# Order of the input transposes and the gate/up work in the self-attention loop of a Perceiver block kernel

A Trainium2 kernel in Tile, reviewed for correctness before it was run.

## The reference

~~~python
import numpy as np
import jax
import jax.numpy as jnp
def _softmax(x, axis=-1):
    return jax.nn.softmax(x, axis=axis)
def _gelu(x):
    return jax.nn.gelu(x, approximate=True)
def _silu(x):
    return jax.nn.silu(x)
def _sigmoid(x):
    return jax.nn.sigmoid(x)
def _layernorm(x, axis=-1, eps=1e-05):
    m = jnp.mean(x, axis=axis, keepdims=True)
    v = jnp.var(x, axis=axis, keepdims=True)
    return (x - m) / jnp.sqrt(v + eps)
def _scatter_add(tgt, idx, src, axis=0):
    return tgt.at[idx].add(src)
def _segment_sum(src, seg, n):
    return jax.ops.segment_sum(src, seg, n)
kernel_name = 'mk_perceiver_d1_seqx_r4_2cb2ee'
def setup_inputs(seed: int=0):
    np.random.seed(seed)
    _w = jnp.asarray
    def _rec_inputs():
        import jax
        import jax.numpy as jnp
        _rk = jax.random.key(seed)
        x = 7.22e-05 + 1 * jax.random.normal(jax.random.fold_in(_rk, 1), (16, 64, 1024), jnp.float32)
        _lenS = 64 - jax.random.randint(jax.random.fold_in(_rk, 7), (16,), 0, max(1, 64 // 4) + 1, jnp.int32)
        _lenS2 = 1024 - jax.random.randint(jax.random.fold_in(_rk, 8), (16,), 0, max(1, 1024 // 4) + 1, jnp.int32)
        _ctx_4096P = jax.random.normal(jax.random.fold_in(_rk, 11), (16, 16, 1024), jnp.float32)
        _ctx_4096c = jax.random.dirichlet(jax.random.fold_in(_rk, 511), 0.3 * jnp.ones((16,), jnp.float32), (16, 1024))
        _ctx_4096t = jnp.einsum('bsk,bkd->bsd', _ctx_4096c, _ctx_4096P)
        _ctx_4096t = _ctx_4096t * jax.lax.rsqrt(jnp.mean(jnp.square(_ctx_4096t)) + 1e-12) * 0.953939
        ctx_4096 = 4.13588e-05 + 0.999923 * (_ctx_4096t + 0.3 * jax.random.normal(jax.random.fold_in(_rk, 611), (16, 1024, 1024), jnp.float32))
        return (x, ctx_4096)
    x, ctx_4096 = _rec_inputs()
    def _L0_xattn_setup():
        import jax, jax.numpy as jnp
        import numpy as np
        DIM = 1024
        NUM_HEADS = 32
        NUM_KV_HEADS = 8
        HEAD_DIM = DIM // NUM_HEADS
        KV_DIM = DIM // (NUM_HEADS // NUM_KV_HEADS)
        B, S = (1, 512)
        key = jax.random.key(seed)
        ks = jax.random.split(key, 7)
        w_scale = DIM ** (-0.5)
        return {'query': jax.random.normal(ks[0], (B, S, DIM), jnp.float32), 'key': jax.random.normal(ks[1], (B, S, DIM), jnp.float32), 'value': jax.random.normal(ks[2], (B, S, DIM), jnp.float32), 'Wq': jax.random.normal(ks[3], (DIM, DIM), jnp.float32) * w_scale, 'Wk': jax.random.normal(ks[4], (DIM, KV_DIM), jnp.float32) * w_scale, 'Wv': jax.random.normal(ks[5], (DIM, KV_DIM), jnp.float32) * w_scale, 'Wo': jax.random.normal(ks[6], (DIM, DIM), jnp.float32) * w_scale}
    _L0_xattn_all = _L0_xattn_setup()
    _L0_xattn_in = {k: v for k, v in _L0_xattn_all.items() if k in ('Wq', 'Wk', 'Wv', 'Wo')}
    del _L0_xattn_all
    def _L0_attn_setup():
        import jax, jax.numpy as jnp
        import numpy as np
        EMBED = 1024
        H = 32
        KV = 8
        D = EMBED // H
        REP = H // KV
        def _rope(t, cos, sin):
            t = t.reshape(*t.shape[:-1], 2, D // 2)
            t1, t2 = (t[..., 0, :], t[..., 1, :])
            return jnp.concatenate([t1 * cos - t2 * sin, t1 * sin + t2 * cos], axis=-1)
        key = jax.random.key(seed)
        ks = jax.random.split(key, 7)
        B, S = (1, 512)
        x = jax.random.normal(ks[0], (B, S, EMBED), dtype=jnp.float32)
        wq = jax.random.normal(ks[1], (EMBED, EMBED), dtype=jnp.float32) * 0.02
        bq = jax.random.normal(ks[2], (EMBED,), dtype=jnp.float32) * 0.02
        wk = jax.random.normal(ks[3], (EMBED, KV * D), dtype=jnp.float32) * 0.02
        bk = jax.random.normal(ks[4], (KV * D,), dtype=jnp.float32) * 0.02
        wv = jax.random.normal(ks[5], (EMBED, KV * D), dtype=jnp.float32) * 0.02
        bv = jax.random.normal(ks[6], (KV * D,), dtype=jnp.float32) * 0.02
        return {'x': x, 'wq': wq, 'bq': bq, 'wk': wk, 'bk': bk, 'wv': wv, 'bv': bv}
    _L0_attn_all = _L0_attn_setup()
    _L0_attn_in = {k: v for k, v in _L0_attn_all.items() if k in ('wq', 'bq', 'wk', 'bk', 'wv', 'bv')}
    del _L0_attn_all
    def _L0_ffn_setup():
        import jax, jax.numpy as jnp
        import numpy as np
        import math
        SQRT7 = math.sqrt(7.0)
        EPS = 1e-05
        def int4_quant(x):
            beta = jnp.mean(jnp.abs(x), axis=-1, keepdims=True)
            x_q = jnp.clip(jnp.round(x * SQRT7 / (beta + EPS)), -8, 7)
            return x_q * (beta * SQRT7) / SQRT7
        def int8_quant(x):
            gamma = jnp.max(jnp.abs(x), axis=-1, keepdims=True)
            x_q = jnp.clip(jnp.round(x * 127.0 / (gamma + EPS)), -128, 127)
            return x_q * gamma / 127.0
        def bitlinear(x, w, scale):
            w_mean = jnp.mean(jnp.abs(w))
            w_q = jnp.clip(jnp.round(w / (w_mean + EPS)), -1.0, 1.0)
            w_eff = w_q * w_mean * scale
            return jnp.einsum('...i,oi->...o', x, w_eff)
        key = jax.random.key(seed)
        ks = jax.random.split(key, 4)
        H, I = (1024, 2752)
        B, S = (2, 512)
        x = jax.random.normal(ks[0], (B, S, H), dtype=jnp.float32)
        w_gate = jax.random.uniform(ks[1], (I, H), jnp.float32, -1.0, 1.0) / np.sqrt(H)
        w_up = jax.random.uniform(ks[2], (I, H), jnp.float32, -1.0, 1.0) / np.sqrt(H)
        w_down = jax.random.uniform(ks[3], (H, I), jnp.float32, -1.0, 1.0) / np.sqrt(I)
        ones = jnp.ones((1,), jnp.float32)
        return {'x': x, 'w_gate': w_gate, 'w_up': w_up, 'w_down': w_down, 's_gate': ones, 's_up': ones, 's_down': ones}
    _L0_ffn_all = _L0_ffn_setup()
    _L0_ffn_in = {k: v for k, v in _L0_ffn_all.items() if k in ('w_gate', 'w_up', 'w_down', 's_gate', 's_up', 's_down')}
    del _L0_ffn_all
    return {'x': x, 'ctx_4096': ctx_4096, 'L0_xattn_Wq': _L0_xattn_in['Wq'], 'L0_xattn_Wk': _L0_xattn_in['Wk'], 'L0_xattn_Wv': _L0_xattn_in['Wv'], 'L0_xattn_Wo': _L0_xattn_in['Wo'], 'L0_attn_wq': _L0_attn_in['wq'], 'L0_attn_bq': _L0_attn_in['bq'], 'L0_attn_wk': _L0_attn_in['wk'], 'L0_attn_bk': _L0_attn_in['bk'], 'L0_attn_wv': _L0_attn_in['wv'], 'L0_attn_bv': _L0_attn_in['bv'], 'L0_ffn_w_gate': _L0_ffn_in['w_gate'], 'L0_ffn_w_up': _L0_ffn_in['w_up'], 'L0_ffn_w_down': _L0_ffn_in['w_down'], 'L0_ffn_s_gate': _L0_ffn_in['s_gate'], 'L0_ffn_s_up': _L0_ffn_in['s_up'], 'L0_ffn_s_down': _L0_ffn_in['s_down']}
def reference(x, ctx_4096, L0_xattn_Wq, L0_xattn_Wk, L0_xattn_Wv, L0_xattn_Wo, L0_attn_wq, L0_attn_bq, L0_attn_wk, L0_attn_bk, L0_attn_wv, L0_attn_bv, L0_ffn_w_gate, L0_ffn_w_up, L0_ffn_w_down, L0_ffn_s_gate, L0_ffn_s_up, L0_ffn_s_down):
    import jax
    import jax.numpy as jnp
    def _L0_xattn_ref(query, key, value, Wq, Wk, Wv, Wo):
        import jax, jax.numpy as jnp
        import numpy as np
        DIM = 1024
        NUM_HEADS = 32
        NUM_KV_HEADS = 8
        HEAD_DIM = DIM // NUM_HEADS
        KV_DIM = DIM // (NUM_HEADS // NUM_KV_HEADS)
        B, S = (1, 512)
        b, sq, _ = query.shape
        _, sk, _ = key.shape
        rep = NUM_HEADS // NUM_KV_HEADS
        q = (query @ Wq).reshape(b, sq, NUM_HEADS, HEAD_DIM).transpose(0, 2, 1, 3)
        k = (key @ Wk).reshape(b, sk, NUM_KV_HEADS, HEAD_DIM).transpose(0, 2, 1, 3)
        v = (value @ Wv).reshape(b, sk, NUM_KV_HEADS, HEAD_DIM).transpose(0, 2, 1, 3)
        k = jnp.repeat(k, rep, axis=1)
        v = jnp.repeat(v, rep, axis=1)
        scale = HEAD_DIM ** (-0.5)
        scores = jnp.einsum('bhqd,bhkd->bhqk', q, k) * scale
        probs = jax.nn.softmax(scores, axis=-1)
        out = jnp.einsum('bhqk,bhkd->bhqd', probs, v)
        out = out.transpose(0, 2, 1, 3).reshape(b, sq, DIM)
        return out @ Wo
    def _L0_attn_ref(x, wq, bq, wk, bk, wv, bv):
        import jax, jax.numpy as jnp
        import numpy as np
        EMBED = 1024
        H = 32
        KV = 8
        D = EMBED // H
        REP = H // KV
        def _rope(t, cos, sin):
            t = t.reshape(*t.shape[:-1], 2, D // 2)
            t1, t2 = (t[..., 0, :], t[..., 1, :])
            return jnp.concatenate([t1 * cos - t2 * sin, t1 * sin + t2 * cos], axis=-1)
        B, S, E = x.shape
        xq = (x @ wq + bq).reshape(B, S, H, D)
        xk = (x @ wk + bk).reshape(B, S, KV, D)
        xv = (x @ wv + bv).reshape(B, S, KV, D)
        inv_freq = 1.0 / 10000.0 ** (jnp.arange(0, D, 2, dtype=jnp.float32) / D)
        ang = jnp.arange(S, dtype=jnp.float32)[:, None] * inv_freq[None, :]
        cos, sin = (jnp.cos(ang)[:, None, :], jnp.sin(ang)[:, None, :])
        q = _rope(xq, cos, sin)
        k = _rope(xk, cos, sin)
        k = jnp.repeat(k, REP, axis=2)
        v = jnp.repeat(xv, REP, axis=2)
        scores = jnp.einsum('bqhd,bkhd->bhqk', q, k) / jnp.sqrt(jnp.float32(D))
        probs = jax.nn.softmax(scores.astype(jnp.float32), axis=-1)
        out = jnp.einsum('bhqk,bkhd->bqhd', probs, v).reshape(B, S, E)
        return out
    def _L0_ffn_ref(x, w_gate, w_up, w_down, s_gate, s_up, s_down):
        import jax, jax.numpy as jnp
        import numpy as np
        import math
        SQRT7 = math.sqrt(7.0)
        EPS = 1e-05
        def int4_quant(x):
            beta = jnp.mean(jnp.abs(x), axis=-1, keepdims=True)
            x_q = jnp.clip(jnp.round(x * SQRT7 / (beta + EPS)), -8, 7)
            return x_q * (beta * SQRT7) / SQRT7
        def int8_quant(x):
            gamma = jnp.max(jnp.abs(x), axis=-1, keepdims=True)
            x_q = jnp.clip(jnp.round(x * 127.0 / (gamma + EPS)), -128, 127)
            return x_q * gamma / 127.0
        def bitlinear(x, w, scale):
            w_mean = jnp.mean(jnp.abs(w))
            w_q = jnp.clip(jnp.round(w / (w_mean + EPS)), -1.0, 1.0)
            w_eff = w_q * w_mean * scale
            return jnp.einsum('...i,oi->...o', x, w_eff)
        xq = int4_quant(x)
        gate = bitlinear(xq, w_gate, s_gate)
        up = bitlinear(xq, w_up, s_up)
        gate = jnp.square(jax.nn.relu(gate))
        inter = int8_quant(up * gate)
        return bitlinear(inter, w_down, s_down)
    x = x + _L0_xattn_ref(_layernorm(x, axis=-1), ctx_4096, ctx_4096, L0_xattn_Wq, L0_xattn_Wk, L0_xattn_Wv, L0_xattn_Wo)
    x = x + _L0_attn_ref(_layernorm(x, axis=-1), L0_attn_wq, L0_attn_bq, L0_attn_wk, L0_attn_bk, L0_attn_wv, L0_attn_bv)
    x = x + _L0_ffn_ref(_layernorm(x, axis=-1), L0_ffn_w_gate, L0_ffn_w_up, L0_ffn_w_down, L0_ffn_s_gate, L0_ffn_s_up, L0_ffn_s_down)
    return x
_drawn_inputs = setup_inputs
def setup_inputs(seed=0):
    import zlib
    import numpy as np
    out = dict(_drawn_inputs(seed))
    spreads = {}
    factors = {'L0_attn_bq': 3.548, 'L0_attn_bk': 4.228}
    for name, (base, spread) in spreads.items():
        noise = np.random.default_rng([zlib.crc32(name.encode()), seed]).standard_normal(out[name].shape)
        drawn = base * np.exp(spread * noise) if base else spread * noise
        out[name] = jnp.asarray(drawn.astype(out[name].dtype))
    for name, factor in factors.items():
        out[name] = (out[name] * factor).astype(out[name].dtype)
    return out
~~~

## The kernel before

This version produced NaN or inf:

~~~text
NonfiniteError: the PE array's copy of I-8551's weights has 31 nan elements, 0.189208984375%
~~~

~~~python
import math
from contextlib import ExitStack
import numpy as np
import concourse.bass as bass
import concourse.tile as tile
from concourse import bass_isa, mybir
from concourse.masks import make_identity
from concourse._compat import with_exitstack
F32 = mybir.dt.float32
BF = mybir.dt.bfloat16
F8 = mybir.dt.float8e4
AF = mybir.ActivationFunctionType
ALU = mybir.AluOpType
AX = mybir.AxisListType
PSUM = bass.MemoryType.PSUM
DRAM = bass.MemoryType.DRAM
P = 128
DIM = 1024
B = 16
NQ = 64
NK = 1024
NT = B * NQ // P
KC = DIM // P
HD = 32
KVD = 256
INTER = 2752
NCH = 8
CW = INTER // NCH
NIC = (INTER + P - 1) // P
LAST = INTER - (NIC - 1) * P
NW = INTER * DIM
EPS = 1e-5
SCALE = HD ** -0.5
SQRT7 = math.sqrt(7.0)
MAGIC = 12582912.0
ARENA = 166.75
@with_exitstack
def kernel_body(
    ctx: ExitStack,
    tc: tile.TileContext,
    x: bass.AP,
    ctxT: bass.AP,
    wq: bass.AP,
    wkv: bass.AP,
    wo: bass.AP,
    wq2: bass.AP,
    wkv2: bass.AP,
    bq: bass.AP,
    bk: bass.AP,
    bv: bass.AP,
    wg: bass.AP,
    wu: bass.AP,
    wd: bass.AP,
    sg: bass.AP,
    su: bass.AP,
    sd: bass.AP,
    rope: bass.AP,
    out: bass.AP,
):
    nc = tc.nc
    const = ctx.enter_context(tc.tile_pool(name="const", bufs=1))
    small = ctx.enter_context(tc.tile_pool(name="small", bufs=6))
    xpool = ctx.enter_context(tc.tile_pool(name="x", bufs=1))
    arenap = ctx.enter_context(tc.tile_pool(name="arena", bufs=1))
    ps_t = ctx.enter_context(tc.tile_pool(name="ps_t", bufs=2, space=PSUM))
    ps_m = ctx.enter_context(tc.tile_pool(name="ps_m", bufs=2, space=PSUM))
    ps_w = ctx.enter_context(tc.tile_pool(name="ps_w", bufs=1, space=PSUM))
    def t_tile(shape, dtype, name):
        return ps_t.tile(shape, dtype, tag="t", name=name)
    def m_tile(name):
        return ps_m.tile([P, 512], F32, tag="m", name=name)
    arena = arenap.tile([P, int(ARENA * 256)], F32, name="arena")
    def place(kb, shape, dtype=F32):
        first, n = round(kb * 256), math.prod(shape) * mybir.dt.size(dtype)
        a = arena[:, first : first + (n + 3) // 4]
        if dtype != F32:
            a = a.bitcast(dtype)
        a = a[:, : math.prod(shape)]
        if len(shape) > 1:
            names = [f"a{i}" for i in range(len(shape))]
            sizes = dict(zip(names[1:], shape[1:]))
            a = a.rearrange(f"p ({' '.join(names)}) -> p {' '.join(names)}", **sizes)
        return a
    class Ring:
        def __init__(self, *kbs):
            self.kbs, self.n = kbs, 0
        def next(self, shape, dtype=F32):
            kb = self.kbs[self.n % len(self.kbs)]
            self.n += 1
            return place(kb, shape, dtype)
    ident = const.tile([P, P], F32, name="ident")
    make_identity(nc, ident)
    ident_b = const.tile([P, P], BF, name="ident_b")
    nc.vector.tensor_copy(ident_b, ident)
    neg_half = const.tile([P, 1], F32, name="neg_half")
    nc.gpsimd.memset(neg_half, -0.5)
    ones = const.tile([P, HD], F32, name="ones")
    nc.vector.memset(ones, 1.0)
    pick = const.tile([P, 2, HD], F32, name="pick")
    nc.vector.memset(pick, 0.0)
    for g in range(2):
        nc.vector.memset(pick[:, g, g : g + 1], 1.0)
    minus = const.tile([P, P], BF, name="minus")
    nc.vector.memset(minus, -1.0)
    parts = []
    for i in range(2):
        pt = const.tile([P, 2, 4, HD], BF, name=f"parts{i}")
        nc.gpsimd.memset(pt, 0.0)
        parts.append(pt)
    bq_sb = const.tile([P, 8], F32, name="bq_sb")
    bk_sb = const.tile([P, 2], F32, name="bk_sb")
    asum = const.tile([P, 3, NCH], F32, name="asum")
    tot = const.tile([P, 3], F32, name="tot")
    wmean = const.tile([P, 3], F32, name="wmean")
    thr = const.tile([P, 3], F32, name="thr")
    nthr = const.tile([P, 3], F32, name="nthr")
    wscale = const.tile([P, 3], F32, name="wscale")
    beta = const.tile([P, NT], F32, name="beta")
    cgate = const.tile([P, NT], F32, name="cgate")
    cup = const.tile([P, NT], F32, name="cup")
    for i, s in enumerate((sg, su, sd)):
        nc.scalar.dma_start(wscale[:, i : i + 1], s.to_broadcast([P, 1]))
    dram = ctx.enter_context(tc.tile_pool(name="dram", bufs=1, space=DRAM))
    ternary = [
        [dram.tile([P, INTER], F8, name=f"ternary{m}_{c}") for c in range(NCH)] for m in range(2)
    ]
    ternary_d = dram.tile([NCH, P, INTER], F8, name="ternary2")
    ternary.append([ternary_d[c] for c in range(NCH)])
    xs = []
    for t in range(NT):
        xt = xpool.tile([P, DIM], F32, tag=f"x{t}", name=f"x{t}")
        nc.sync.dma_start(xt, x[bass.ts(t, P), :])
        xs.append(xt)
    def layernorm(dst, src, name):
        stats = small.tile([P, 2, 6], F32, tag="stats", name=f"st_{name}")
        for i in range(2):
            nc.vector.bn_stats(stats[:, i, :], src[:, bass.ts(i, 512)])
        mv = small.tile([P, 2], F32, tag="mv", name=f"mv_{name}")
        nc.vector.bn_aggr(mv, stats.rearrange("p a b -> p (a b)"))
        ve = small.tile([P, 1], F32, tag="ve", name=f"ve_{name}")
        nc.vector.tensor_scalar_add(ve, mv[:, 1:2], EPS)
        rstd = small.tile([P, 1], F32, tag="rstd", name=f"rs_{name}")
        nc.gpsimd.tensor_tensor(rstd, ve, neg_half, ALU.pow)
        nc.vector.tensor_scalar(dst, src, mv[:, 0:1], rstd, ALU.subtract, ALU.mult)
    qa = [place(16 * g, [B * 4 * NQ]) for g in range(2)]
    queries = [a.rearrange("p (b r q) -> p b r q", r=4, q=NQ) for a in qa]
    outputs = [a.rearrange("p (t r b q) -> p t r b q", r=4, b=2, q=NQ) for a in qa]
    kv_ring = Ring(32, 40, 48, 56)
    stream = Ring(64, 80)
    p_ring = Ring(112, 120, 128)
    acc_ring = Ring(136, 140)
    ws_at, low_at, ternary_at = 144, 154.75, 157.4375
    sh_ring = Ring(160.25, 161.25)
    rs_ring = Ring(162.25, 163.25)
    aside_ring = Ring(164.25, 165.25)
    def load(src):
        st = stream.next([KC, 512])
        nc.sync.dma_start(st, src)
        return st
    def matmul_steps(out, lhsT, rhs, done):
        made = []
        def piece(first):
            if first:
                made.append(out())
            for k in range(0, 4) if first else range(4, KC):
                nc.tensor.matmul(
                    made[0], lhsT=lhsT(k), rhs=rhs(k), start=(k == 0), stop=(k == KC - 1)
                )
            if not first:
                done(made[0])
        return [lambda: piece(True), lambda: piece(False)]
    wqs = [load(wq[g]) for g in range(2)]
    wkvs = place(96, [KC, 512])
    nc.scalar.dma_start(wkvs, wkv)
    nc.scalar.dma_start(bq_sb, bq)
    nc.scalar.dma_start(bk_sb, bk)
    def transposed(dst, xn, name, tile, engines):
        for i in range(2):
            tp = tile(f"{name}_{i}")
            tp = tp.rearrange("p (k q) -> p k q", k=4)
            for k in range(4):
                nc.tensor.transpose(tp[:, k, :], xn[:, bass.ts(i * 4 + k, P)], ident)
            if engines[i] == "act":
                nc.scalar.copy(dst[i], tp)
            else:
                nc.vector.tensor_copy(dst[i], tp)
    def tt_tile(name):
        return t_tile([P, 512], F32, name)
    def norm_transposed(half):
        xT = [kv_ring.next([4, 512]) for i in range(2)]
        for tl in range(4):
            t = half * 4 + tl
            xn = p_ring.next([DIM])
            layernorm(xn, xs[t], f"n1_{t}")
            cols = bass.ts(tl, P)
            transposed([a[:, :, cols] for a in xT], xn, f"n1p_{t}", tt_tile, ("act", "dve"))
        return xT
    def query(half, g, r, xT):
        dst = queries[g][:, half * 8 : half * 8 + 8, r, :]
        return matmul_steps(
            lambda: m_tile(f"q_{half}_{g}_{r}"),
            lambda k: wqs[g][:, k, bass.ts(r, P)],
            lambda k: xT[k // 4][:, k % 4, :],
            lambda ps: nc.scalar.mul(dst, ps.rearrange("p (b q) -> p b q", q=NQ), SCALE),
        )
    ctx_halves = {}
    def load_context(b, h):
        ctx_halves[b, h] = load(ctxT[b, h])
    def project(b):
        kT = kv_ring.next([2, NK])
        v = kv_ring.next([8, KVD])
        key_steps, value_steps = [], []
        def keys(h, g):
            return matmul_steps(
                lambda: m_tile(f"k_{b}_{h}_{g}"),
                lambda k: wkvs[:, k, bass.ts(g, P)],
                lambda k: ctx_halves[b, h][:, k, :],
                lambda ps: nc.scalar.copy(kT[:, g, bass.ts(h, 512)], ps),
            )
        def values(h, kt):
            ps = m_tile(f"v_{b}_{h}_{kt}")
            for k in range(KC):
                nc.tensor.matmul(
                    ps[:, :KVD],
                    lhsT=ctx_halves[b, h][:, k, bass.ts(kt, P)],
                    rhs=wkvs[:, k, KVD:],
                    start=(k == 0),
                    stop=(k == KC - 1),
                )
            nc.scalar.copy(v[:, h * 4 + kt, :], ps[:, :KVD])
        for h in range(2):
            key_steps.append(keys(h, 0) + keys(h, 1))
            value_steps.append([lambda h=h, kt=kt: values(h, kt) for kt in range(4)])
        return kT, v, key_steps, value_steps
    wd_flat = wd.rearrange("i h -> (i h)").rearrange("(c p f) -> c p f", c=NCH, p=P)
    slices = [(m, c) for m in range(3) for c in range(NCH)]
    loaded = []
    def weight_source(m, c):
        return wd_flat[c] if m == 2 else (wg, wu)[m][c].rearrange("p k o -> p (k o)")
    def load_slice(i):
        if i < 2 * len(slices):
            m, c = slices[i % len(slices)]
            st = place(ws_at, [INTER])
            nc.sync.dma_start(st, weight_source(m, c))
            loaded.append((i, m, c, st))
    def treat_slice():
        if not loaded:
            return
        i, m, c, st = loaded.pop()
        if i < len(slices):
            nc.vector.tensor_reduce(
                asum[:, m, c : c + 1], st, AX.X, ALU.add, apply_absolute_value=True
            )
        else:
            low = place(low_at, [INTER], F8)
            nc.vector.tensor_scalar(low, st, nthr[:, m : m + 1], None, ALU.is_lt, saturate=False)
            q = place(ternary_at, [INTER], F8)
            nc.vector.scalar_tensor_tensor(
                q, st, thr[:, m : m + 1], low, ALU.is_gt, ALU.subtract, saturate=False
            )
            nc.sync.dma_start(ternary[m][c], q)
        if i + 1 != len(slices):
            load_slice(i + 1)
    def thresholds():
        nc.vector.tensor_reduce(tot, asum, AX.X, ALU.add)
        nc.gpsimd.partition_all_reduce(wmean, tot, P, bass_isa.ReduceOp.add)
    def thresholds_end():
        nc.vector.tensor_scalar_mul(wmean, wmean, 1.0 / NW)
        nc.vector.tensor_scalar(thr, wmean, EPS, 0.5, ALU.add, ALU.mult)
        nc.vector.tensor_scalar_mul(nthr, thr, -1.0)
        nc.vector.tensor_tensor(wscale, wscale, wmean, ALU.mult)
        load_slice(len(slices))
    def in_parts(to, m):
        rest = small.tile([P, 32], F32, tag="rest")
        rest = rest[:, : math.prod(m.shape[1:])].rearrange("p (a b) -> p a b", b=m.shape[2])
        nc.vector.tensor_copy(to[:, :, :, 0], m)
        nc.vector.tensor_tensor(rest, m, to[:, :, :, 0], ALU.subtract)
        nc.vector.tensor_copy(to[:, :, :, 1], rest)
        nc.vector.tensor_tensor(to[:, :, :, 2], rest, to[:, :, :, 1], ALU.subtract)
    aside = [None, None]
    class Unit:
        def __init__(self, n, kT, v):
            self.n, self.b, self.g, self.kT, self.v = n, n // 2, n % 2, kT, v
            self.top = small.tile([P, 2, 2, 4], F32, tag="top8", name=f"top_{n}")
            self.pts = []
        def columns(self, first, n):
            return slice(self.b * 256 + first, self.b * 256 + first + n)
        def by_query(self, i):
            rp, h = i // 2, i % 2
            w = ps_w.tile([P, 4, 512], F32, tag="w", name=f"s_{self.n}_{i}")
            for jj in range(4):
                rows = bass.ts(jj, HD)
                nc.tensor.matmul(
                    w[:, jj, :],
                    lhsT=qa[self.g][rows, self.columns(rp * P, P)],
                    rhs=self.kT[rows, self.g, bass.ts(h, 512)],
                    start=True,
                    stop=True,
                )
            nc.vector.tensor_reduce(self.top[:, h, rp, :], w, AX.X, ALU.max)
        def shift(self):
            flat = lambda a: a.rearrange("p r j -> p (r j)")
            m = small.tile([P, 8], F32, tag="max8", name=f"max_{self.n}")
            nc.vector.tensor_tensor(m, flat(self.top[:, 0]), flat(self.top[:, 1]), ALU.max)
            in_parts(parts[self.n % 2], m.rearrange("p (r j) -> p r j", r=2))
        def turn(self):
            n, to = self.n, parts[self.n % 2]
            tp = t_tile([P, 2 * P], BF, f"shp_{n}")
            for rp in range(2):
                nc.tensor.transpose(
                    tp[:, bass.ts(rp, P)], to[:, rp].rearrange("p j c -> p (j c)"), ident_b
                )
            self.sh = sh_ring.next([2, 256], BF)
            nc.scalar.copy(self.sh, tp[:, None, :].to_broadcast([P, 2, 256]))
        def by_key(self, i):
            w = ps_w.tile([P, 4, 2, 256], F32, tag="w", name=f"t_{self.n}_{i}")
            for jj in range(4):
                rows = bass.ts(jj, HD)
                nc.tensor.matmul(
                    w[:, jj].rearrange("p a c -> p (a c)"),
                    lhsT=minus[rows, :],
                    rhs=self.sh[rows].rearrange("p a c -> p (a c)"),
                    start=True,
                    stop=False,
                )
            for a in range(2):
                for jj in range(4):
                    rows = bass.ts(jj, HD)
                    nc.tensor.matmul(
                        w[:, jj, a, :],
                        lhsT=self.kT[rows, self.g, bass.ts(i * 2 + a, P)],
                        rhs=qa[self.g][rows, self.columns(0, 256)],
                        start=False,
                        stop=(a == 1),
                    )
            pt = p_ring.next([4, 2, 256])
            flat = lambda a: a.rearrange("p j a c -> p (j a c)")
            nc.scalar.activation(flat(pt), flat(w), AF.Exp)
            self.pts.append(pt)
        def add_up(self, i):
            pt = self.pts[i]
            if i == 0:
                self.acc = acc_ring.next([4, 256])
                nc.vector.tensor_tensor(self.acc, pt[:, :, 0], pt[:, :, 1], ALU.add)
            else:
                for a in range(2):
                    nc.vector.tensor_tensor(self.acc, self.acc, pt[:, :, a], ALU.add)
        def values(self, waves):
            if waves[0] == 0:
                self.po = tt_tile(f"o_{self.n}")
            for i in waves:
                for a in range(2):
                    kt = i * 2 + a
                    for jj in range(4):
                        nc.tensor.matmul(
                            self.po[bass.ts(jj, HD), 0:256],
                            lhsT=self.v[:, kt, bass.ts(self.g * 4 + jj, HD)],
                            rhs=self.pts[i][:, jj, a, :],
                            start=(kt == 0),
                            stop=(kt == 7),
                        )
        def finish(self):
            for jj in range(4):
                nc.tensor.matmul(
                    self.po[bass.ts(jj, HD), 256:512],
                    lhsT=ones,
                    rhs=self.acc[:, jj, :],
                    start=True,
                    stop=True,
                )
            rs = rs_ring.next([256])
            nc.vector.reciprocal(rs, self.po[:, 256:512])
            view = outputs[self.g][:, self.b // 2]
            split = lambda a: a.rearrange("p (r q) -> p r q", q=NQ)
            if self.b % 2 == 0:
                aside[self.g] = aside_ring.next([256])
                nc.vector.tensor_tensor(aside[self.g], self.po[:, 0:256], rs, ALU.mult)
            else:
                nc.vector.tensor_tensor(
                    view[:, :, 1, :], split(self.po[:, 0:256]), split(rs), ALU.mult
                )
                nc.gpsimd.tensor_copy(view[:, :, 0, :], split(aside[self.g]))
    wos = []
    def project_out(t, h):
        ps = m_tile(f"wo_{t}_{h}")
        for k in range(KC):
            nc.tensor.matmul(
                ps,
                lhsT=outputs[k // 4][:, t, k % 4, :, :],
                rhs=wos[h][:, k, :],
                start=(k == 0),
                stop=(k == KC - 1),
            )
        cols = bass.ts(h, 512)
        nc.vector.tensor_tensor(xs[t][:, cols], ps, xs[t][:, cols], ALU.add)
    n2T = [None, None]
    n2_ring = Ring(144, 148)
    n2s = {}
    kT2 = place(112, [2, B, NQ])
    v2 = place(120, [NT, KVD])
    sh2_ring = Ring(128, 130)
    oS = place(132, [2, 4, 2, NQ])
    sS = place(136, [4, 2, NQ])
    parts2 = [place(138 + 2 * i, [8, 4, HD], BF) for i in range(2)]
    p2_ring = Ring(32, 40)
    biased_ring = Ring(156, 158)
    turned_ring = Ring(160, 162)
    rope_sb = place(164, [2 * NQ])
    bv_sb = place(164.5, [KVD])
    wkvs2 = place(96, [KC, 512])
    wqs2 = []
    swap = [(i + HD // 2) % HD for i in range(HD)]
    def norm2(t):
        n2s[t] = n2_ring.next([DIM])
        layernorm(n2s[t], xs[t], f"n2_{t}")
    def transpose2(t, tile):
        half, tl = t // 4, t % 4
        if n2T[half] is None:
            n2T[half] = [kv_ring.next([4, 512]) for i in range(2)]
        cols = bass.ts(tl, P)
        transposed([a[:, :, cols] for a in n2T[half]], n2s[t], f"n2p_{t}", tile, ("act", "dve"))
    def rotary(dst, ps, bias):
        split = lambda a: a.rearrange("p (b q) -> p b q", q=NQ)
        cos, sin = (
            rope_sb[:, None, i * NQ : (i + 1) * NQ].to_broadcast([P, 8, NQ]) for i in range(2)
        )
        biased, turned = biased_ring.next([512]), turned_ring.next([512])
        nc.scalar.activation(biased, ps, AF.Identity, bias=bias)
        nc.vector.stream_shuffle(turned, biased, swap)
        nc.vector.tensor_tensor(split(turned), split(turned), sin, ALU.mult)
        nc.gpsimd.tensor_tensor(split(biased), split(biased), cos, ALU.mult)
        nc.gpsimd.tensor_tensor(dst, split(biased), split(turned), ALU.add)
    def project2(half):
        bs = slice(half * 8, half * 8 + 8)
        def chunk(name, dst, w, col, bias):
            return matmul_steps(
                lambda: m_tile(f"{name}_{half}"),
                lambda k: w()[:, k, bass.ts(col, P)],
                lambda k: n2T[half][k // 4][:, k % 4, :],
                lambda ps: rotary(dst, ps, bias),
            )
        def values(tl):
            ps = m_tile(f"v2_{half}_{tl}")
            for k in range(KC):
                nc.tensor.matmul(
                    ps[:, :KVD],
                    lhsT=n2T[half][k // 4][:, k % 4, bass.ts(tl, P)],
                    rhs=wkvs2[:, k, KVD:],
                    start=(k == 0),
                    stop=(k == KC - 1),
                )
            nc.vector.tensor_tensor(v2[:, half * 4 + tl, :], ps[:, :KVD], bv_sb, ALU.add)
        steps = []
        for g in range(2):
            steps += chunk(f"k2_{g}", kT2[:, g, bs, :], lambda: wkvs2, g, bk_sb[:, g : g + 1])
        steps += [lambda tl=tl: values(tl) for tl in range(4)]
        for g in range(2):
            for r in range(4):
                n = g * 4 + r
                steps += chunk(
                    f"q2_{n}",
                    queries[g][:, bs, r, :],
                    lambda g=g: wqs2[g],
                    r,
                    bq_sb[:, n : n + 1],
                )
        return steps
    class Tile2:
        def __init__(self, t, w):
            self.t, self.w = t, w
        def by_query(self):
            t = self.t
            s = self.w.rearrange("p j (c k) -> p j c k", k=NQ)
            for c in range(8):
                b2, g, rp = c // 4, c // 2 % 2, c % 2
                for jj in range(4):
                    rows = bass.ts(jj, HD)
                    nc.tensor.matmul(
                        s[:, jj, c, :],
                        lhsT=qa[g][rows, bass.ds((2 * t + b2) * 256 + rp * P, P)],
                        rhs=kT2[rows, g, 2 * t + b2, :],
                        start=True,
                        stop=True,
                    )
            top = small.tile([P, 4, 8], F32, tag="top32", name=f"top2_{t}")
            nc.vector.tensor_reduce(top, s, AX.X, ALU.max)
            in_parts(parts2[t % 2], top.rearrange("p j c -> p c j"))
        def turn(self):
            tp = t_tile([P, 8 * P], BF, f"shp2_{self.t}")
            for c in range(8):
                nc.tensor.transpose(
                    tp[:, bass.ts(c, P)],
                    parts2[self.t % 2][:, c].rearrange("p j k -> p (j k)"),
                    ident_b,
                )
            self.sh = sh2_ring.next([2, 2, 256], BF)
            nc.scalar.copy(self.sh.rearrange("p b g c -> p (b g c)"), tp)
        def by_key(self):
            t = self.t
            s = self.w.rearrange("p j (g c) -> p j g c", g=2)
            for b2 in range(2):
                for jj in range(4):
                    rows = bass.ts(jj, HD)
                    nc.tensor.matmul(
                        self.w[bass.ts(b2, NQ), jj, :],
                        lhsT=minus[rows, 0:NQ],
                        rhs=self.sh[rows, b2].rearrange("p g c -> p (g c)"),
                        start=True,
                        stop=False,
                    )
            for g in range(2):
                for b2 in range(2):
                    for jj in range(4):
                        rows = bass.ts(jj, HD)
                        b = 2 * t + b2
                        nc.tensor.matmul(
                            s[bass.ts(b2, NQ), jj, g, :],
                            lhsT=kT2[rows, g, b, :],
                            rhs=qa[g][rows, bass.ts(b, 256)],
                            start=False,
                            stop=(g == 1),
                        )
            self.p = p2_ring.next([4, 2, 256])
            nc.scalar.activation(
                self.p.rearrange("p j g c -> p (j g c)"),
                self.w.rearrange("p j c -> p (j c)"),
                AF.Exp,
                scale=SCALE,
            )
        def values(self):
            t, p, w = self.t, self.p, self.w
            for g in range(2):
                for jj in range(4):
                    for b2 in range(2):
                        rows = bass.ts(b2, NQ)
                        nc.tensor.matmul(
                            w[bass.ts(jj, HD), b2, bass.ts(g, 256)],
                            lhsT=v2[rows, t, bass.ts(g * 4 + jj, HD)],
                            rhs=p[rows, jj, g, :],
                            start=True,
                            stop=True,
                        )
            for g in range(2):
                for jj in range(4):
                    for b2 in range(2):
                        rows = bass.ts(b2, NQ)
                        nc.tensor.matmul(
                            w[bass.ts(jj, HD), 2 + b2, 0:256],
                            lhsT=pick[rows, g, :],
                            rhs=p[rows, jj, g, :],
                            start=(g == 0),
                            stop=(g == 1),
                        )
            for b2 in range(2):
                nc.scalar.copy(
                    oS[:, :, :, b2, :], w[:, b2].rearrange("p (g r q) -> p g r q", g=2, q=NQ)
                )
            nc.scalar.copy(
                sS.rearrange("p r b q -> p b r q"),
                w[:, 2:4, 0:256].rearrange("p b (r q) -> p b r q", q=NQ),
            )
        def finish(self):
            t, w = self.t, self.w
            flat = lambda a: a.rearrange("p b q -> p (b q)")
            for r in range(4):
                nc.tensor.transpose(w[:, 2, bass.ts(r, P)], flat(sS[:, r]), ident)
            for g in range(2):
                for r in range(4):
                    nc.tensor.transpose(w[:, g, bass.ts(r, P)], flat(oS[:, g, r]), ident)
            rt = small.tile([P, 4, 4, 2], F32, tag="rt", name=f"rt_{t}")
            nc.vector.reciprocal(
                rt, w[:, 2].rearrange("p (r j c) -> p r j c", r=4, j=4)[:, :, :, 0:2]
            )
            done = oS.rearrange("p g r b q -> p g (r b q)")
            for g in range(2):
                nc.vector.tensor_tensor(
                    done[:, g].rearrange("p (j r d) -> p r j d", j=4, r=4),
                    w[:, g].rearrange("p (r j d) -> p r j d", r=4, j=4),
                    rt[:, :, :, g : g + 1].to_broadcast([P, 4, 4, HD]),
                    ALU.mult,
                )
            nc.gpsimd.tensor_tensor(xs[t], xs[t], done.rearrange("p g c -> p (g c)"), ALU.add)
    xn3_at, xq_at = 142, 146
    xqT = [place(148 + 2 * t if t < 4 else 148 + 2 * t, [KC, P], BF) for t in range(NT)]
    inter = [place((48 if t < 4 else 0) + 10.75 * (t % 4), [INTER]) for t in range(NT)]
    wb_ring = Ring(*(96 + 2.6875 * i for i in range(4)), 91.25, 106.75)
    relu_ring = Ring(94, 109.5)
    prod_ring = Ring(164, 165.375)
    wds = place(112, [NIC, DIM], F8)
    q_ring = Ring(134, 139.5)
    qT_ring = Ring(145, 150.5)
    xq3 = {}
    wbs = {}
    def quantize(t):
        xn = place(xn3_at, [DIM])
        layernorm(xn, xs[t], f"n3_{t}")
        b = beta[:, t : t + 1]
        nc.vector.tensor_reduce(b, xn, AX.X, ALU.add, apply_absolute_value=True)
        nc.vector.tensor_scalar_mul(b, b, 1.0 / DIM)
        rb = small.tile([P, 1], F32, tag="rb", name=f"rb_{t}")
        nc.vector.tensor_scalar_add(rb, b, EPS)
        nc.vector.reciprocal(rb, rb)
        nc.vector.tensor_scalar(xn, xn, SQRT7, rb, ALU.mult, ALU.mult)
        nc.vector.tensor_scalar(xn, xn, -8.0, 7.0, ALU.max, ALU.min)
        xq3[t] = place(xq_at, [DIM], BF)
        nc.vector.tensor_scalar(xq3[t], xn, MAGIC, MAGIC, ALU.add, ALU.subtract)
        nc.vector.tensor_scalar_mul(cgate[:, t : t + 1], b, wscale[:, 0:1])
        nc.vector.tensor_scalar_mul(cup[:, t : t + 1], b, wscale[:, 1:2])
    def transpose3(t):
        tp = t_tile([P, KC, P], BF, f"xqp_{t}")
        for k in range(KC):
            nc.tensor.transpose(tp[:, k, :], xq3[t][:, bass.ts(k, P)], ident_b)
        nc.scalar.copy(xqT[t], tp)
    def fetch(n):
        wbs[n] = []
        for i in range(2):
            q = wb_ring.next([KC, CW], F8)
            nc.sync.dma_start(q.rearrange("p k o -> p (k o)"), ternary[i][n % NCH])
            wbs[n].append(q)
    def gate_up(n, t, banks):
        c = n % NCH
        made = []
        for i in range(2):
            ps = banks(i)
            for k in range(KC):
                nc.tensor.matmul(
                    ps[:, :CW],
                    lhsT=xqT[t][:, k, :],
                    rhs=wbs[n][i][:, k, :],
                    start=(k == 0),
                    stop=(k == KC - 1),
                )
            made.append(ps)
        relu, prod = relu_ring.next([CW]), prod_ring.next([CW])
        nc.scalar.activation(relu, made[0][:, :CW], AF.Relu, scale=cgate[:, t : t + 1])
        nc.vector.scalar_tensor_tensor(
            prod, made[1][:, :CW], cup[:, t : t + 1], relu, ALU.mult, ALU.mult
        )
        nc.gpsimd.tensor_tensor(inter[t][:, bass.ts(c, CW)], prod, relu, ALU.mult)
    cos_down, q8, qTs = {}, {}, {}
    def quantize8(t):
        gamma = small.tile([P, 1], F32, tag="gamma", name=f"gamma_{t}")
        rg = small.tile([P, 1], F32, tag="rg", name=f"rg_{t}")
        def magnitude():
            nc.vector.tensor_reduce(gamma, inter[t], AX.X, ALU.max, apply_absolute_value=True)
            nc.vector.tensor_scalar_add(rg, gamma, EPS)
            nc.vector.reciprocal(rg, rg)
        def scale():
            nc.vector.tensor_scalar(inter[t], inter[t], 127.0, rg, ALU.mult, ALU.mult)
        def rounded():
            q8[t] = q_ring.next([INTER], BF)
            nc.vector.tensor_scalar(q8[t], inter[t], MAGIC, MAGIC, ALU.add, ALU.subtract)
            co = small.tile([P, 1], F32, tag="co", name=f"co_{t}")
            nc.vector.tensor_scalar(co, gamma, 1.0 / 127.0, wscale[:, 2:3], ALU.mult, ALU.mult)
            cos_down[t] = co
        return [magnitude, scale, rounded]
    def fetch_down():
        wd_rows = ternary_d.rearrange("c p f -> (c p f)").rearrange("(i h) -> i h", h=DIM)
        full = (NIC - 1) * P
        nc.gpsimd.memset(wds[LAST:, NIC - 1, :], 0.0)
        nc.sync.dma_start(
            wds[:, : NIC - 1, :], wd_rows[:full].rearrange("(c p) h -> p c h", p=P)
        )
        nc.sync.dma_start(wds[:LAST, NIC - 1, :], wd_rows[full:])
    def transpose8(t):
        def piece(c0):
            if c0 == 0:
                qTs[t] = qT_ring.next([NIC, P], BF)
                nc.gpsimd.memset(qTs[t][LAST:, NIC - 1, :], 0.0)
            q, qT = q8[t], qTs[t]
            n = min(8, NIC - c0)
            tp = t_tile([P, 8, P], BF, f"qp_{t}_{c0}")
            full = n if c0 + n < NIC else n - 1
            for c in range(full):
                nc.tensor.transpose(tp[:, c, :], q[:, bass.ts(c0 + c, P)], ident_b)
            if full < n:
                nc.tensor.transpose(tp[:LAST, full, :], q[:, (NIC - 1) * P :], ident_b)
            nc.scalar.copy(qT[:, c0 : c0 + full, :], tp[:, :full, :])
            if full < n:
                nc.scalar.copy(qT[:LAST, NIC - 1, :], tp[:LAST, full, :])
        return [lambda c0=c0: piece(c0) for c0 in range(0, NIC, 8)]
    def down(t, h):
        cols = bass.ts(h, 512)
        ps = m_tile(f"d_{t}_{h}")
        for c in range(NIC):
            nc.tensor.matmul(
                ps,
                lhsT=qTs[t][:, c, :],
                rhs=wds[:, c, cols],
                start=(c == 0),
                stop=(c == NIC - 1),
            )
        nc.vector.scalar_tensor_tensor(
            xs[t][:, cols], ps, cos_down[t], xs[t][:, cols], ALU.mult, ALU.add
        )
        nc.sync.dma_start(out[bass.ts(t, P), cols], xs[t][:, cols])
    fillers = []
    def fill(n=1):
        for _ in range(n):
            if fillers:
                fillers.pop(0)()
    with tc.manual_schedule():
        for half in range(2):
            xT = norm_transposed(half)
            for g in range(2):
                for r in range(4):
                    for step in query(half, g, r, xT):
                        step()
                if half == 1:
                    load_context(0, g)
        kT, v, key_steps, value_steps = project(0)
        for step in key_steps[0] + key_steps[1]:
            step()
        fillers += value_steps[0] + value_steps[1]
        load_slice(0)
        unit, last = None, None
        tiles = [(kT, v)]
        for n in range(-1, 2 * B):
            b = n // 2
            if n >= 0 and n % 2 == 0:
                fill(len(fillers))
                if b + 1 < B:
                    load_context(b + 1, 1)
                    kT, v, key_steps, value_steps = project(b + 1)
                    tiles.append((kT, v))
                    for h in range(2):
                        fillers += key_steps[h] + value_steps[h]
                else:
                    nc.sync.dma_start(wkvs2, wkv2)
                    for t in range(NT - 1):
                        fillers += [lambda t=t: project_out(t, 0)]
                        if 1 <= t <= 4:
                            fillers += [lambda t=t: transpose2(t - 1, m_tile)]
                        fillers += [lambda t=t: (project_out(t, 1), t < 4 and norm2(t))]
            following = Unit(n + 1, *tiles[(n + 1) // 2]) if n + 1 < 2 * B else None
            for i in range(4):
                if following:
                    following.by_query(i)
                    fill(2 if n < 0 else 1)
                    if i == 3:
                        following.shift()
                if n >= 0:
                    if i % 2 == 0:
                        treat_slice()
                    elif n == 12:
                        (thresholds if i == 1 else thresholds_end)()
                if i == 1 and n % 2 == 1:
                    if b + 2 < B:
                        load_context(b + 2, 0)
                    elif b + 2 == B:
                        wos.append(load(wo[0]))
                if unit:
                    unit.by_key(i)
                    if i == 0 and last:
                        last.values((2, 3))
                        last.finish()
                    if i == 2:
                        unit.values((0, 1))
                    if i == 3 and following:
                        following.turn()
                    fill()
                    unit.add_up(i)
            if n == 2 * B - 3:
                wos.append(load(wo[1]))
            if not unit:
                following.turn()
            last, unit = unit, following
        last.values((2, 3))
        fill()
        last.finish()
        fill(len(fillers))
        for h in range(2):
            project_out(NT - 1, h)
        nc.sync.dma_start(rope_sb, rope)
        nc.sync.dma_start(bv_sb, bv.to_broadcast([P, KVD]))
        for g in range(2):
            wqs2.append(load(wq2[g]))
        for p in parts2:
            nc.gpsimd.memset(p, 0.0)
        for n, step in enumerate(project2(0)):
            step()
            if n % 2 == 1 and n < 8:
                norm2(4 + n // 2)
            if n % 2 == 1 and 2 < n < 10:
                transpose2(4 + n // 2 - 1, tt_tile)
        fillers += project2(1)
        w = ps_w.tile([P, 4, 512], F32, tag="w", name="w2")
        fill(2)
        for t in range(NT):
            two = Tile2(t, w)
            if t == NT // 2 - 2:
                for n in range(3):
                    fetch(n)
            if t == NT // 2:
                fill(len(fillers))
                steps = []
                for n in range(NCH):
                    for tt in range(NT // 2):
                        last_of = tt == NT // 2 - 1
                        steps.append(
                            lambda n=n, tt=tt, last_of=last_of: (
                                gate_up(n, tt, lambda i: m_tile(f"gu_{n}_{tt}_{i}")),
                                last_of and fetch(n + 3),
                            )
                        )
                steps[3:7] = steps[4:7] + [steps[3]]
                fillers += steps
                fill(2)
            more = 2 if t >= NT // 2 else 1
            two.by_query()
            if t:
                quantize(t - 1)
            fill(2)
            two.turn()
            fill(more)
            two.by_key()
            fill(more)
            if t:
                transpose3(t - 1)
            two.values()
            fill()
            two.finish()
            fill()
        fill(len(fillers))
        fetch_down()
        quantize(NT - 1)
        steps = [(n, t) for n in range(NCH, 2 * NCH) for t in range(NT // 2, NT)]
        steps[3:7] = steps[4:7] + [steps[3]]
        beside = {8 + 2 * i: step for i, step in enumerate(sum(map(quantize8, range(4)), []))}
        beside[3] = lambda: transpose3(NT - 1)
        for t in range(2):
            for i, step in enumerate(transpose8(t)):
                beside[13 + 8 * t + 2 * i] = step
            beside[18 + 8 * t] = lambda t=t, step=beside[18 + 8 * t]: (
                step(),
                down(t, 0),
                down(t, 1),
            )
        for i, (n, t) in enumerate(steps):
            gate_up(n, t, lambda j: w[:, 2 * (i % 2) + j, :])
            if i in beside:
                beside[i]()
            if t == NT - 1 and n + 3 < 2 * NCH:
                fetch(n + 3)
        for step in transpose8(2):
            step()
        for t in range(2, NT):
            if t + 2 < NT:
                for step in quantize8(t + 2):
                    step()
            down(t, 0)
            if t + 1 < NT:
                for step in transpose8(t + 1):
                    step()
            down(t, 1)
def _rope_constants():
    inv = np.float32(1.0) / np.float32(10000.0) ** (
        np.arange(0, HD, 2, dtype=np.float32) / np.float32(HD)
    )
    ang = np.arange(NQ, dtype=np.float32)[:, None] * inv.astype(np.float32)[None, :]
    rows = np.arange(P) % (HD // 2)
    sign = np.where(np.arange(P) % HD < HD // 2, -1.0, 1.0).astype(np.float32)
    cos, sin = np.cos(ang).astype(np.float32), np.sin(ang).astype(np.float32)
    return np.concatenate([cos.T[rows], sin.T[rows] * sign[:, None]], axis=1)
def _query_weights(w):
    return w.reshape(KC, P, 2, 4, 4, HD).transpose(2, 1, 0, 4, 3, 5).reshape(2, P, KC, 512)
def _kv_weights(wk, wv):
    return np.concatenate([wk, wv], axis=1).reshape(KC, P, 512).transpose(1, 0, 2)
def _up_weights(w):
    return w.reshape(NCH, CW, KC, P).transpose(0, 3, 2, 1)
def kernel(**inputs):
    import concourse.bacc as bacc
    from concourse.bass_utils import run_bass_kernel_spmd
    a = {k: np.asarray(v) for k, v in inputs.items()}
    arrays = {
        "x": a["x"].reshape(B * NQ, DIM),
        "ctxT": a["ctx_4096"].reshape(B, 2, 512, KC, P).transpose(0, 1, 4, 3, 2),
        "wq": _query_weights(a["L0_xattn_Wq"]),
        "wkv": _kv_weights(a["L0_xattn_Wk"], a["L0_xattn_Wv"]),
        "wo": a["L0_xattn_Wo"]
        .reshape(2, 4, 4, HD, 2, 512)
        .transpose(4, 1, 3, 0, 2, 5)
        .reshape(2, P, 8, 512),
        "wq2": _query_weights(a["L0_attn_wq"]),
        "wkv2": _kv_weights(a["L0_attn_wk"], a["L0_attn_wv"]),
        "bq": a["L0_attn_bq"].reshape(2, 4, 4, HD).transpose(1, 3, 0, 2).reshape(P, 8),
        "bk": a["L0_attn_bk"].reshape(2, P).T,
        "bv": a["L0_attn_bv"].reshape(1, KVD),
        "wg": _up_weights(a["L0_ffn_w_gate"]),
        "wu": _up_weights(a["L0_ffn_w_up"]),
        "wd": a["L0_ffn_w_down"].T,
        "sg": a["L0_ffn_s_gate"].reshape(1, 1),
        "su": a["L0_ffn_s_up"].reshape(1, 1),
        "sd": a["L0_ffn_s_down"].reshape(1, 1),
        "rope": _rope_constants(),
    }
    arrays = {f"in_{k}": np.ascontiguousarray(v) for k, v in arrays.items()}
    nc = bacc.Bacc("TRN2", target_bir_lowering=False, num_devices=1)
    args = [
        nc.dram_tensor(k, v.shape, mybir.dt.from_np(v.dtype), kind="ExternalInput").ap()
        for k, v in arrays.items()
    ]
    args.append(nc.dram_tensor("out_0", (B * NQ, DIM), F32, kind="ExternalOutput").ap())
    with tile.TileContext(nc) as tc:
        kernel_body(tc, *args)
    r = run_bass_kernel_spmd(nc, [arrays], core_ids=[0])
    return r.results[0]["out_0"].reshape(B, NQ, DIM)
~~~

## The change

While each of the last four two-batch tiles of self-attention runs, the kernel slips feed-forward gate/up steps for the first four token tiles between its stages to keep TensorE busy. The change issues `transpose3(t - 1)` straight after `two.by_key()`, ahead of the second `fill(more)`. The quantized, transposed activations `xqT[t - 1]` are then in place before the filler steps that multiply with them. The amount of work and the buffers stay the same.

~~~diff
--- before.py
+++ after.py
@@ -813,11 +813,11 @@
             fill(2)
             two.turn()
             fill(more)
             two.by_key()
-            fill(more)
             if t:
                 transpose3(t - 1)
+            fill(more)
             two.values()
             fill()
             two.finish()
             fill()
~~~

## The check

The check is the build for the chip, then a run in the instruction-level simulator with its race detector on. The run must end, and the outputs must be finite and agree with the reference within bounds. The ways it can end:

A. it passes
B. a data race: two accesses to the same memory (SBUF, PSUM or DRAM) that nothing orders, a PSUM bank conflict among them
C. a semaphore race: a wait that different increments can meet, or an increment or clear that is not ordered with a wait and can change what the wait sees
D. deadlock or hang: instructions wait on each other for ever, whether the build finds the cycle, the simulator stops, or the run times out
E. NaN or inf turns up in an output or on the way
F. wrong values: finite, but they differ from the reference by more than the check allows
G. a read of memory that was never written or still holds another tile's data, or an access out of bounds
H. the build refuses the kernel: no space, an operand or instruction that the hardware rules do not allow, or a check of the builder such as low-precision accumulation
I. the chip stops the program with an error

## The review, before the run

**The old NaN.** `xqT[3]` is at 154..156 KB, whose first part last held fp32 weight slices (`ws_at` covers 144..154.75). Reading fp32 low halves as bf16 makes about 1 in 256 NaN: 8192/256 = 32 expected in a 128×128 weight tile, 31 reported.

Trace t = 4. After `steps[3:7] = steps[4:7] + [steps[3]]` the order is (0,0) (0,1) (0,2) (1,0) (1,1) (1,2) (0,3) (1,3). Three `fill(2)` calls run the first six before `by_key`. The old `fill(more)` then ran (0,3) before `transpose3(3)`; now the transpose comes first. That fault is closed.

**Second gate/up phase.** `beside[3]` transposes tile 7, and (8,7) is at index 6. Safe.

**Weight ring `wb_ring`, six slots.** `fetch(n + 3)` follows the last use of `wbs[n]` in both phases. Safe within the ring.

**First fill of that ring: least trust.** `if t == NT // 2 - 2` fires at the top of t = 2 and calls `fetch(0..2)`. The slots in order are 96, 98.6875, 101.375, 104.0625, 91.25 and 106.75 KB. Five are in `wkvs2` (96..112). The fifth covers 91.25..93.94, inside the `stream` slot 80..96.

Which weights are in that slot? `load` is called twice for `wq`, 32 times for context and twice for `wo`, 36 in all. So `wqs2[0]` is at 64 and `wqs2[1]` at 80.

Is `wqs2[1]` dead by then? `project2(1)` has 4 key + 4 value + 16 query steps = 24. Two run before the loop, then six per trip for t < 4 (2+1+1+1+1) while steps remain. At the top of t = 2, 14 have run. Steps 0..7 are done, so `wkvs2` is dead. Steps 16..23, all g = 1 queries of batches 8..15, are still queued and read `wqs2[1]` during t = 2 and 3.

They therefore read fp8 ternary bytes as fp32. With 2 KB per k, the damage is k = 5 columns 320..511 and k = 6 columns 0..495. Bytes 0x00, 0x38 and 0xB8 give fp32 magnitudes near 1e-5 or below: finite, effectively zero weights. Each g = 1 query loses one to two of its eight contraction blocks.

Tile's tracking honours traced order: the DMA waits for earlier reads and later matmuls wait for the DMA. This is therefore neither a race nor a NaN. The arena is one tile, so no stale-tile refusal arises.

**Size of the error.** A block of 128 inputs with weight spread 0.02 contributes about 0.23 to q, whose spread is 0.64. Scores shift by roughly 0.15 to 0.2, and the attention output by about 0.013 in half the channels of half the batches. Int4 rounding flips follow. Dropping `bq` entirely (spread 0.07) would move q about a third as much per affected element, and the inputs scale that bias up, presumably to make it visible. The bound should notice.

**Checked and safe.**
- `p2_ring` (32..48) overlaps `n2T[0]`, dead after `project2(0)`; `n2T[1]` is at 48..64.
- `inter[0..3]` (48..91) is first written at t = 4, after `project2(1)` has ended.
- `inter[4..7]` (0..43) is written after the last Tile2.
- `xqT[0..3]` (148..156) does not meet `biased_ring` or `turned_ring` (156..164); `xqT[4]` is written at t = 5.
- `q_ring` and `qT_ring`: each slot's transposes or `down` calls precede its next writer.
- `wds` (112..134) loads after all Tile2 work.
- PSUM: `m` has two buffers and no step holds more than two; `t` tiles other than `po` are short-lived, and beside `po` only one is live at a time. Accumulation groups sharing a bank sit in other quadrants or never resume after a clear.
- Slice counts: 24 treated for n = 0..11, thresholds at n = 12, 24 more for n = 13..24.
- The moved lines add no tile and no semaphore, and create no cycle.

Chances: A 12%, B 2%, C 1%, D 1%, E 3%, F 78%, G 1%, H 1%, I 1%.

Forecast: F

## The result

The version gave wrong values.

~~~text
output 0 (16, 64, 1024): relative error 3.046e-02 (under 2e-2 is asked for); farthest at (12, 53, 472): -5.659090518951416 for -7.58427095413208
~~~

## The repair

A later version passed the same check. Against the failing version:

~~~diff
--- before.py
+++ after.py
@@ -789,10 +789,11 @@
         for t in range(NT):
             two = Tile2(t, w)
             if t == NT // 2 - 2:
-                for n in range(3):
+                for n in range(2):
                     fetch(n)
             if t == NT // 2:
                 fill(len(fillers))
+                fetch(2)
                 steps = []
                 for n in range(NCH):
                     for tt in range(NT // 2):
~~~

## Which parts matter

Each of these was run through the same check:

- only the part of the repair at lines 796 to 796 (from `steps = []`) of the failing version: gave wrong values ("output 0 (16, 64, 1024): relative error 6.529e-01 (under 2e-2 is asked for); farthest at (2, 63, 413): -3.067861557006836 for 26.234935760498047")

## Why

**The fault.** Two rings of addresses overlap while one is still needed.

`wb_ring` has six slots, at 96, 98.6875, 101.375, 104.0625, 91.25 and 106.75 KB. Each `fetch` takes two, so `fetch(2)` takes 91.25 and 106.75. A slot is 8 × 344 = 2752 bytes, and the fifth therefore covers 91.25 to 93.9375 KB.

`load` runs twice for `wq`, 32 times for the context and twice for `wo`. `stream` alternates between 64 and 80, so `wqs2[0]` is at 64 and `wqs2[1]` fills 80 to 96. `fetch(2)` writes inside `wqs2[1]`.

**The order of events.** `project2(1)` has 24 steps: 4 for keys, 4 for values, 8 for g = 0 queries, and 8 (steps 16 to 23) for g = 1 queries. Two run before the loop and six in each of t = 0 and t = 1, so 14 have run when `if t == NT // 2 - 2:` fires at t = 2. Steps 16 to 23 still have to read `wqs2[1]`, and run in t = 2 and t = 3.

The fetch comes first in program order, so those matmuls read ternary fp8 bytes as fp32 weights. Bytes 0x00, 0x38 and 0xB8 give magnitudes of at most about 9e-5, against a weight spread of 0.02. The lost parts are columns 320 to 511 of k = 5 and columns 0 to 495 of k = 6. Queries in g = 1 for batches 8 to 15 lose one to two of eight contraction blocks.

The values stay finite and the accesses are ordered, so the comparison is what objects. The farthest element is in batch 12, within the damaged half. Its column, 472, belongs to g = 0, which the damaged heads do not write directly. The error there must have come through the later layer norm and feed-forward part.

**The change under review.** Moving `transpose3(t - 1)` ahead of `fill(more)` did not create this fault. The fetch lines are the same in the earlier version, which stopped on the NaN. The move itself matters: at t = 4 the fill after `by_key` runs step (0,3), which needs `xqT[3]`.

**The repair.** `range(2)` keeps only fetches whose four slots lie in 96 to 106.75. That is inside `wkvs2`, whose last readers are steps 0 to 7, already issued at t = 2. `fetch(2)` then runs after `fill(len(fillers))` at t = 4, when every `project2(1)` step has been issued and `wqs2[1]` is dead. The cause is removed, since the write now follows the last read.

The two lines belong together. With the added `fetch(2)` alone, chunk 2 is fetched twice. The second fetch takes slots 96 and 98.6875 again, over chunk 0, before any `gate_up(0, ...)`. Tiles 0 to 3 then use chunk 2's weights for chunk 0. `fetch(3)`, issued in step (0,3), overwrites chunk 1 before step (1,3) reads it. That run gave relative error 6.529e-01, with its farthest element in batch 2, which is tile 1. Its early fetch also remains. `range(2)` alone would leave `wbs[2]` unset when `gate_up(2, ...)` is reached (not run).

**Not settled.** No run measures the intermediate queries, so how the loss becomes 3.046e-02 through softmax and the int4 and int8 rounding is inferred.

## On a chip

By the code, yes: the early DMA puts ternary bytes over live query weights and the later matmuls read them in the same program order, so a chip would also give finite wrong values with no error raised. This rests on the addresses and the step counts in the code; no run on a chip is shown.

## The review in hindsight

The review named the fault and the letter. The deciding step was to ask whether `wqs2[1]` was dead when `fetch(0..2)` ran. It settled that by counting 36 `load` calls to place `wqs2[1]` at 80, and 14 of 24 filler steps issued by the top of t = 2. It then noted that one arena tile with tracked order leaves neither a race nor a stale-tile refusal, which left wrong values.

One detail was loose. It said the bytes give "fp32 magnitudes near 1e-5 or below". With a top byte of 0x38 the value lies between about 3e-5 and 9e-5. That is still far below 0.02, so "effectively zero weights" holds.

Its estimate of the final error was rough, ending in "The bound should notice". The measured 3.046e-02 against 2e-2 shows that the margin was not wide.

## What to carry to other kernels

When buffers are placed by hand in one arena, list every address a prefetch ring hands out and find the last reader of whatever was there, including work still waiting in a filler queue. Count the queue at the point of the prefetch; ordered overlapping accesses can leave only wrong values to report. Every extra prefetch takes the ring's next slots and shifts the later ones: adding the late fetch without removing the early one made the error far larger. After one fault that stops a run is cured, look again at unchanged lines, because the earlier stop may have hidden them.
